# A change to a kernel

A Trainium2 kernel in raw Bass. Each change is traced through the code before it is run; then its result is given, and at the end why.

## The inputs

From the reference program:

~~~python
kernel_name = 'mk_gps_d2_gnn_r16_dc8b11'
~~~

The reference program's inputs, by name, type and shape:

~~~text
x: float32 [6250, 256]
src: int32 [106250]
dst: int32 [106250]
edge_attr_4: float32 [106250, 4]
edge_attr_8: float32 [106250, 8]
node_vec1: float32 [6250, 1]
L0_gnn_W: float32 [256, 256]
L0_gnn_att_src: float32 [4, 64]
L0_gnn_att_dst: float32 [4, 64]
L0_gnn_bias: float32 [256]
L0_mix_w_qkv: float32 [256, 768]
L0_mix_b_qkv: float32 [768]
L0_mix_kln_g: float32 [32]
L0_mix_kln_b: float32 [32]
L0_mix_vln_g: float32 [32]
L0_mix_vln_b: float32 [32]
L0_mix_w1: float32 [256, 256]
L0_mix_b1: float32 [256]
L0_mix_w2: float32 [256, 256]
L0_mix_b2: float32 [256]
L0_ffn_Wr: float32 [256, 8]
L0_ffn_br: float32 [8]
L0_ffn_W1: float32 [8, 256, 512]
L0_ffn_b1: float32 [8, 512]
L0_ffn_W2: float32 [8, 512, 256]
L0_ffn_b2: float32 [8, 256]
L0_ffn_gamma: float32 [256]
L0_ffn_beta: float32 [256]
L1_gnn_sc_w0: float32 [64, 64]
L1_gnn_sc_w1: float32 [64, 64]
L1_gnn_lin1_w0: float32 [64, 64]
L1_gnn_lin1_w1: float32 [64, 64]
L1_gnn_fc_w1: float32 [8, 64]
L1_gnn_fc_w2: float32 [64, 256]
L1_gnn_lin2_w00: float32 [64, 64]
L1_gnn_lin2_w01: float32 [64, 64]
L1_gnn_lin2_w10: float32 [64, 64]
L1_gnn_lin2_w11: float32 [64, 64]
L1_mix_Wqkv: float32 [1536, 256]
L1_mix_Wout: float32 [256, 512]
L1_mix_bout: float32 [256]
L1_ffn_attention_mask: float32 [8, 1, 1, 256]
L1_ffn_wr: float32 [256, 1]
L1_ffn_br: float32 [1]
L1_ffn_w1: float32 [256, 1024]
L1_ffn_b1: float32 [1024]
L1_ffn_w2: float32 [1024, 256]
L1_ffn_b2: float32 [256]
~~~

## The kernel

This version passes the check below. Parts that the changes do not touch are left out, as marked.

~~~python
from contextlib import ExitStack, contextmanager
import concourse.bass as bass
from concourse import mybir
F32 = mybir.dt.float32
I32 = mybir.dt.int32
BF16 = mybir.dt.bfloat16
U32 = mybir.dt.uint32
U16 = mybir.dt.uint16
ALU = mybir.AluOpType
ACT = mybir.ActivationFunctionType
AX = mybir.AxisListType
N = 6250
# ... lines 13 to 19 left out
GT = 5
# ... lines 21 to 34 left out
T1 = SUB * ST
GE1 = P * T1
# ... lines 37 to 89 left out
def hold(eng, sem, value):
    eng.wait_ge(sem, value)
    eng.nop(nofuse=True)
# ... lines 93 to 114 left out
def front0(env, acc, den, iota, adst_all):
# ... lines 116 to 120 left out
    with ExitStack() as ctx:
# ... lines 122 to 144 left out
        s_w, s_dst, s_src, s_mm, s_row, s_dp, s_tb, s_zp = (
# ... lines 146 to 152 left out
        with nc.Block() as block:
            @block.sync
            def _(sp):
# ... lines 156 to 176 left out
                def step(u, s, lo, hi):
# ... lines 178 to 182 left out
                    elif lo == 9:
# ... lines 184 to 231 left out
            def _(v):
# ... lines 233 to 260 left out
                def relative():
                    nc.vector.tensor_copy(dstT[:, 0:FULL * GT], dstI[:, 0:FULL * GT])
                    nc.vector.tensor_copy(dstT[0:TAIL, FULL * GT:ETILES], dstI[0:TAIL, FULL * GT:ETILES])
                    v.wait_ge(s_row, 1)
# ... lines 265 to 353 left out
            def _(pe):
# ... lines 355 to 363 left out
                def products(u, s, lo):
                    pe.wait_ge(s_xnT, u + 1)
                    for t in range(2):
                        if lo >= 1:
                            pe.wait_ge(s_hrow, 2 * u + t - 1)
                        for k in range(2):
                            last = nc.tensor.matmul(pH[0:R, t, 0:C + 8], xnT[:, s % 4, k, t * R:t * R + R], wga[:, k, :],
                                                    start=k == 0, stop=k == 1)
                        last.then_inc(s_h, 1)
                def ranges():
                    pe.wait_ge(s_mm, 1)
                    for i in range(2):
                        to = pR[:, GROUPS * i:GROUPS * i + GROUPS]
                        nc.tensor.matmul(to[:, 0:FULL], ones[0:QB, :], gdiag[:, i, :, :].rearrange("q b n -> q (b n)"),
                                         start=True, stop=True)
                        last = nc.tensor.matmul(to[:, FULL:GROUPS], ones[0:1, :], gmt[:, i:i + 1], start=True, stop=True)
                    last.then_inc(s_row, 1)
                def step(u, s, lo, hi):
                    if lo == 7:
                        ranges()
                    transposes(u, s % 2, lo)
                    if lo == 1:
                        pe.wait_ge(s_wga, 1)
                    if lo >= 1:
                        products(u - 1, (s - 1) % 4, lo - 1)
                    if lo == CHUNKS - 1:
                        products(u, s, lo)
                chunks_unrolled(pe, step)
def window_loop(env, iotaW, one_pass, dma_sems, groups, sems, width, bases):
    nc, baseI, spanI = env["nc"], env["baseI"], env["spanI"]
    span = nc.values_load(spanI[0:1, 0:1], min_val=0, max_val=N - 1)
    with nc.Fori(0, span + 1, width):
        one_pass()
        with nc.Block() as block:
            @block.vector
            def _(v):
                nc.vector.tensor_scalar(iotaW, iotaW, float(width), None, ALU.add)
                nc.vector.tensor_scalar(baseI[:, 0:bases], baseI[:, 0:bases], float(width), float(N), ALU.add, ALU.min)
                v.drain()
            @block.gpsimd
            def _(pool):
                nc.gpsimd.inc_swdge_sem(dma_sems, [16 * groups] * len(dma_sems), mode="sub")
                clear(pool, sems)
def one_hots(nc, env, iota, out, g):
    return nc.vector.tensor_tensor(
        out=out, in0=iota.unsqueeze(1).broadcast_to([P, GT, W]),
        in1=env["dstRel"][:, bass.ds(g * GT, GT)].unsqueeze(2).broadcast_to([P, GT, W]), op=ALU.is_equal)
def component_columns(t, k, h):
    n = 2 * k + h
    return t[:, 0:64] if n == 0 else t[:, 63 + n:252 + n + 1:3]
def edges0(env, acc, den, pI, adst_all):
    nc, a, sem, ident, ones = (env[k] for k in ("nc", "a", "sem", "ident", "ones"))
    srcI, baseI, g0, g0b = env["srcI"], env["baseI"], env["g0"], env["g0b"]
    pself = env["pself"]
    HD = 32
    LATE = SLOTS * (CHUNKS + 1)
    KEYS = [LATE + i for i in (2, 3, 6, 7, 8, 9)]
    with ExitStack() as ctx:
        sb = lambda n, s, d=F32: ctx.enter_context(nc.sbuf_tensor("e0_" + n, s, d))
        pb = lambda n, s: ctx.enter_context(nc.psum_tensor("e0_" + n, s, F32))
        ix = sb("ix", [P, SLOTS, GT], I32)
        rows = sb("rows", [P, SLOTS, GT, TAB0])
        dw = sb("dw", [W, SLOTS, 3 * H0], BF16)
        oh = sb("oh", [P, SLOTS, GT, W])
        ohT = sb("ohT", [W, 2, GT, P], BF16)
        ee = sb("ee", [P, 6, GT, H0])
        lg = sb("lg", [P, GT, H0])
        p = sb("p", [P, 3, GT, D0])
        ohp = sb("ohp", [P, 3, GT, H0, W])
        wkv = env["wkv0"][:, :].rearrange("p (k n) -> p k n", k=3)
        xk = sb("xk", [128, 2, CH])
        sq = sb("sq", [R, 2 * C])
        kvb = sb("kvb", [R, 2 * C])
        ss, sd, ri = (sb(n, [R, 2, 16]) for n in ("ss", "sd", "ri"))
        kvn = sb("kvn", [R, 2, 4, 129])
        epst = sb("epst", [128, 1])
        pT = pb("pT", [128, 1024])
        pE = pb("pE", [P, 512])
        pU = pb("pU", [128, 2, 512])
        pKV, pS = pb("pKV", [128, 512]), pb("pS", [128, 512])
        iota = pI[:, 0:W]
        eq = pI[:, W:W + GT * W].rearrange("p (j n) -> p j n", n=W)
        s_row = env["s_rows"][0:GT]
        LAG = 2
        s_dw = [sem(f"e0_dw{i}") for i in range(SLOTS)]
        s_ix, s_oh, s_T, s_ohT, s_E, s_lg, s_ed, s_p, s_ohp, s_acc, s_add = (
            sem("e0_" + n) for n in ("ix", "oh", "T", "ohT", "E", "logits", "exponents", "p", "weighted", "acc", "added"))
        s_xk, s_kv, s_sq, s_ss, s_sd, s_kvn, s_ks = (
            sem("kv_" + n) for n in ("x", "products", "squares", "sums", "deviations", "normalized", "added"))
        s_eq = sem("e0_equal")
        s_qw, s_wq, s_ld = sem("kv_weights"), sem("kv_prepared"), sem("ahead_inputs")
        s_bp, s_kvb, s_pb = sem("kv_bias_product"), sem("kv_bias_copied"), sem("kv_bias_placed")
        wqkv = sb("wqkv", [128, 3, 3 * C])
        cm = sb("cm", [128, 3, 8])
        amax, am1, amr, amb = sb("amax", [R, H0]), sb("am1", [H0, 1]), sb("amr", [1, H0]), sb("amb", [128, H0])
        dtab, g_ = sb("dtab", [R, TILES, H0]), sb("g_", [R, TILES, H0])
        w1 = sb("w1", [128, 2, C])
        b1c, bqc, gv = (sb(n, [128, 2]) for n in ("b1c", "bqc", "gv"))
        gk = sb("gk", [128, 2, HD])
        wk1 = env["wk1"][:, :].rearrange("p (b n) -> p b n", b=2)
        turned1 = sb("turned1", [128, 2, 512])
        centre = sb("centre", [128, 128])
        ksum, sv = sb("ksum", [128, 2]), sb("sv", [128, 2])
        wqT = env["wkv0"][:, 0:2 * C].rearrange("p (g n) -> p g n", g=2)
        wq = env["wkv0"][:, 2 * C:4 * C].rearrange("p (k n) -> p k n", k=2)
        m1 = wqkv[:, 0, 0:2 * C].rearrange("p (g n) -> p g n", g=2)
        kdiag, dcol = (wqkv[:, 1, C * i:C * i + C].rearrange("p (g n) -> p g n", g=2) for i in range(2))
        sA, kvT = (wqkv[:, 2, C * i:C * i + C].rearrange("p (g n) -> p g n", g=2) for i in range(2))
        s_fw = sem("fold_weights")
        s_f = {k: sem("fold_" + k) for k in ("wq", "qt", "qtc", "kd", "d", "dc", "kvT", "m", "mc", "g", "gc")}
        blank = sb("blank", [8 * T1, T1 // 2 * P])
        s_blank, s_zd, s_ew, s_kw, s_wo, s_t1, s_tc1 = (
            sem("ahead_" + n) for n in ("blank", "zeros", "weights", "key_weights", "out_weights", "turned", "copied"))
        s_td1 = [sem(f"ahead_stored{i}") for i in range(2)]
        s_am, s_amT, s_am1, s_amr, s_amrc, s_amb, s_gb = (
            sem("tab_" + n) for n in ("max", "T", "max1", "row", "row_copied", "broadcast", "self"))
        def one_pass():
            with nc.Block() as block:
                @block.gpsimd
                def _(pool):
                    def step(g, s, lo, hi, k):
                        if lo < SLOTS:
                            at = srcI[:, g * GT:(g + 1) * GT]
                        else:
# ... lines 488 to 497 stand in the diff
                              .then_inc(s_row[j], 16)
                    blocks(pool, step)
                @block.sync
                def _(sp):
                    def tables():
                        sp.dma_start(wqkv[:, 0:2, :], a["L0_mix_w_qkv"].rearrange("(k p) n -> p k n", p=128))\
                          .then_inc(s_qw, 16)
                        sp.dma_start(wqkv[:, 2, :], a["L0_mix_b_qkv"].rearrange("(o n) -> o n", o=1)
                                     .broadcast_to([128, 3 * C])).then_inc(s_qw, 16)
                    def turned_ahead():
                        for b in range(2):
                            sp.dma_start(wk1[:, b, :].rearrange("p (i k) -> p i k", i=4),
                                         a["L1_mix_Wqkv"].rearrange("(i p) k -> p i k", p=128)[:, 4 + 4 * b:8 + 4 * b, :])\
                              .then_inc(s_kw, 16)
                    def blanks():
                        sp.wait_ge(s_blank, 1)
                        sp.dma_start(env["ew1_d"].rearrange("p k c -> p (k c)"), blank[:, :]).then_inc(s_zd, 16)
                    def fold_weights():
                        sp.dma_start(w1[:, :, :], a["L0_mix_w1"].rearrange("(k p) n -> p k n", p=128)).then_inc(s_fw, 16)
                        sp.dma_start(b1c[:, :], a["L0_mix_b1"].rearrange("(k p) -> p k", p=128)).then_inc(s_fw, 16)
                        sp.dma_start(gk[:, 0, :], a["L0_mix_kln_g"].rearrange("(o d) -> o d", o=1).broadcast_to([128, HD]))\
                          .then_inc(s_fw, 16)
                        sp.dma_start(gk[:, 1, :], a["L0_mix_kln_b"].rearrange("(o d) -> o d", o=1).broadcast_to([128, HD]))\
                          .then_inc(s_fw, 16)
                        for h in range(4):
                            for i, n in enumerate(("L0_mix_vln_g", "L0_mix_vln_b")):
                                sp.dma_start(gv[HD * h:HD * (h + 1), i:i + 1], a[n].rearrange("(d o) -> d o", o=1))\
                                  .then_inc(s_fw, 16)
                    def query_biases():
                        bq = a["L0_mix_b_qkv"].rearrange("(h s d o) -> h s d o", s=3, d=HD, o=1)
                        for h in range(8):
                            sp.dma_start(bqc[HD * (h % 4):HD * (h % 4 + 1), h // 4:h // 4 + 1], bq[h, 0]).then_inc(s_fw, 16)
                    def edge_mlp():
                        sp.wait_ge(s_zd, 16)
                        for j in range(T1):
                            sp.dma_start(env["ew1_d"][8 * j:8 * j + 8, j // 2, 64 * (j % 2):64 * (j % 2) + 64],
                                         a["L1_gnn_fc_w1"]).then_inc(s_ew, 16)
                        for r in range(2):
                            for i, b in enumerate((0, 3, 2, 1)):
                                sp.dma_start(env["ew2_d"][64 * r:64 * r + 64, 64 * i:64 * i + 64],
                                             a["L1_gnn_fc_w2"][:, 64 * b:64 * b + 64]).then_inc(s_ew, 16)
                    def next_stages():
                        w2, crow = env["b0_w2"], env["b0_crow"]
                        sp.dma_start(w2[:, :, :], a["L0_mix_w2"].rearrange("(k p) n -> p k n", p=128)).then_inc(s_ew, 16)
                        sp.dma_start(crow[:, 2, :], row_bc(a["L0_gnn_bias"], 3)).then_inc(s_ew, 16)
                        sp.dma_start(crow[:, 3, :], row_bc(a["L0_mix_b2"], 3)).then_inc(s_ew, 16)
                        wr, br, gam = env["m_wr"], env["m_br"], env["m_gam"]
                        sp.dma_start(wr[:, :, :], a["L0_ffn_Wr"].rearrange("(k p) n -> p k n", p=128)).then_inc(s_ew, 16)
                        sp.dma_start(br[:, :], row_bc(a["L0_ffn_br"], 1)).then_inc(s_ew, 16)
                        sp.dma_start(gam[0:R, 0, :], row_bc(a["L0_ffn_gamma"], R)).then_inc(s_ew, 16)
                        sp.dma_start(gam[0:R, 1, :], row_bc(a["L0_ffn_beta"], R)).then_inc(s_ew, 16)
                    def output_inputs():
                        cv = env["chunk_view"]
                        sp.wait_ge(s_t1, 6)
                        sp.wait_ge(s_f["g"], 1)
                        for u, (xt, ht, xnT) in enumerate(first_inputs(env)):
                            rows_dma(sp, xt, cv(env["x_in"])[u], s_ld)
                            rows_dma(sp, ht, cv(env["tab0"])[u], s_ld)
                            sp.dma_start(xnT, env["xnT_d"][0][:, :, u * CH:u * CH + CH]).then_inc(s_ld, 16)
                        sp.wait_ge(s_ld, 160)
                    def ahead(lo, hi):
                        if lo == SLOTS - 1:
                            blanks()
                            turned_ahead()
                        if lo == LATE:
                            query_biases()
                        if lo == LATE + 1:
                            fold_weights()
                        if lo == LATE + 2:
                            edge_mlp()
                        if lo == LATE + 3:
                            next_stages()
                        if lo == GROUPS - 1:
                            for i in range(2):
                                sp.wait_ge(s_td1[i], 48)
                            output_inputs()
                            sp.wait_ge(s_ew, 16 * (T1 + 8 + 7))
                    def step(g, s, lo, hi, k):
                        if lo == 1:
                            tables()
# ... lines 578 to 641 left out
                def _(v):
# ... lines 643 to 699 left out
                    def exponents(g, s, lo):
                        for j in range(GT):
                            v.wait_ge(s_row[j], 16 * (g + 1))
# ... lines 703 to 841 left out
                def _(pe):
# ... lines 843 to 876 left out
                    def key_weights(n):
# ... lines 878 to 880 left out
                        elif n == 2:
# ... lines 882 to 988 left out
        window_loop(env, iota, one_pass, s_row, GROUPS,
# ... lines 990 to 1001 left out
def back0(env, acc, den):
# ... lines 1003 to 1006 left out
    with ExitStack() as ctx:
# ... lines 1008 to 1038 left out
        def loaded(eng, u, q, lo):
            if q >= 2:
                eng.wait_ge(s_ld[q], (u // 4 + 1) * 80)
            elif lo >= 2:
# ... lines 1043 to 1291 left out
def ffn0(env, z):
# ... lines 1293 to 1296 left out
    with ExitStack() as ctx:
# ... lines 1298 to 1328 left out
        dstT, dstI, gB = part(P, SLOTS1 * T1), part(P, SLOTS1 * T1).bitcast(I32), part(P, SLOTS1 * SUB)
# ... lines 1330 to 1342 left out
        s_dst, s_src, s_mm, s_gd, s_row = (sem("m_" + n) for n in ("dst", "src", "minmax", "range", "range_rows"))
# ... lines 1344 to 1351 left out
        with nc.Block() as block:
            @block.sync
            def _(sp):
# ... lines 1355 to 1369 left out
                def ranges_back():
                    sp.wait_ge(s_gd, 32)
                    sp.dma_start(grow[:, :, :], gd.rearrange("(o i) g -> o i g", o=1)).then_inc(s_row, 16)
                    sp.dma_start(gB[:, :], gd[0:1, :].broadcast_to([P, SLOTS1 * SUB])).then_inc(s_row, 16)
# ... lines 1374 to 1408 left out
                def step(u, s, lo, hi):
# ... lines 1410 to 1412 left out
                    if lo == 0:
# ... lines 1414 to 1419 left out
                        sp.dma_start(srcI[:, 0:SLOTS1 * T1], a["src_tiles1"]).then_inc(s_src, 16)
# ... lines 1421 to 1503 left out
            def _(v):
# ... lines 1505 to 1548 left out
                def relative():
                    v.wait_ge(s_row, 32)
                    nc.vector.tensor_copy(env["baseI"][:, :], grow[:, 0, :])
                    nc.vector.tensor_tensor(out=sp_[:, :], in0=grow[:, 1, :], in1=grow[:, 0, :], op=ALU.subtract)
                    nc.vector.tensor_tensor(out=dstRel[:, 0:SLOTS1 * T1].rearrange("p (g j) -> p g j", j=ST),
# ... lines 1554 to 1558 left out
                    nc.vector.memset(dstRel[:, FULL1 * T1:FULL1 * T1 + whole * ST], -1.0)
                    nc.vector.memset(dstRel[0:part, FULL1 * T1 + whole * ST:FULL1 * T1 + whole * ST + ST], -1.0)
# ... lines 1561 to 1660 left out
                            last.then_inc(s_H, 1)
                def output(u, s, lo):
                    if lo >= 1:
                        pe.wait_ge(s_Or, u)
                    for t in range(2):
                        for f in range(NF):
                            if t == 0 and f % 2 == 0:
                                pe.wait_ge(s_g, NF // 2 * u + f // 2 + 1)
                            last = nc.tensor.matmul(pO[:, t * C:(t + 1) * C], hT[:, s % 2, f, t * R:t * R + R], w2[:, f, :],
                                                    start=f == 0, stop=f == NF - 1)
                    last.then_inc(s_O, 1)
                def turn(u, s, lo):
                    pe.wait_ge(s_xn2, u + 1)
                    if lo >= 1:
                        pe.wait_ge(s_xT, u)
                    for k in range(2):
                        for t in range(2):
                            last = nc.tensor.transpose(pT[:, k * CH + t * R:k * CH + t * R + R],
                                                       xn2[:, s, t, 128 * k:128 * k + 128], ident[0:R, 0:R])
                    last.then_inc(s_T, 1)
                def rows(u, s, lo):
                    pe.wait_ge(s_xT, u + 1)
                    if lo >= 1:
                        pe.wait_ge(s_row2, u)
                    else:
                        pe.wait_ge(s_lins, 1)
                    for t in range(2):
                        for k in range(2):
                            last = nc.tensor.matmul(pY[:, t * C + 128 * k:t * C + 128 * k + 128], xT[:, s, k, t * R:t * R + R],
                                                    lin[:, k, :], start=True, stop=True)
                    last.then_inc(s_Y, 1)
                def step(u, s, lo, hi):
                    if lo == 0:
                        hidden(0, 0, 0)
                    if hi <= CHUNKS - 2:
                        hidden(u + 1, (s + 1) % 4, lo + 1)
                    if lo == 0:
                        pe.wait_ge(s_ws, 1)
                    output(u, s, lo)
                    if lo >= 1:
                        turn(u - 1, (s + 1) % 2, lo - 1)
                    if lo >= 2:
                        rows(u - 2, s % 2, lo - 2)
                    if lo == CHUNKS - 1:
                        turn(u, s % 2, lo)
                        rows(u - 1, (s + 1) % 2, lo)
                        rows(u, s % 2, lo)
                sweep(pe, CHUNKS, step, 4)
def edges1(env, z):
    nc, a, sem, ident = (env[k] for k in ("nc", "a", "sem", "ident"))
    srcI, baseI = env["srcI"], env["baseI"]
    PAIRS = T1 // 2
    QW = SUB * W1
    HID = 512
    with ExitStack() as ctx:
        sb = lambda n, s, d=F32: ctx.enter_context(nc.sbuf_tensor("e1_" + n, s, d))
        pb = lambda n, s: ctx.enter_context(nc.psum_tensor("e1_" + n, s, F32))
        ix = sb("ix", [P, PER, T1], I32)
        rows = sb("rows", [P, PER, T1, C])
        edges = sb("edges", [P, PER, 12 * T1])
        es, ea = (edges[:, :, n * T1:m * T1].rearrange("p s (j f) -> p s j f", f=m - n) for n, m in ((0, 8), (8, 12)))
        esT = sb("esT", [8 * T1, 2, P])
        w1, w2 = env["e1_w1"], env["e1_w2"]
        hT = sb("hT", [128, 2, PAIRS, P])
        oh = sb("oh", [P, 2, T1, 4, W1])
        msg = sb("msg", [P, 2, T1, 8, 64])
        us = sb("us", [QW, 512])
        wkv = sb("wkv", [128, 2, 2 * HID])
        xk = env["m_gam"][:, :, 0:CH]
        kc, vc = (env[n][:, :].rearrange("p (i c) -> p i c", i=2) for n in ("keys", "values"))
        small = env["pself"][:, :, :].rearrange("p t h -> p (t h)")
        ssk, ssv, ab, sd, ri = (small[:, TILES + 16 * i:TILES + 16 * i + 16].rearrange("p (t h) -> p t h", t=2) for i in range(5))
        ta = small[:, TILES + 80:TILES + 88]
        pH = pb("pH", [128, 512])
        pT = pH[0:8 * T1, P * PAIRS:P * (PAIRS + 1)]
        pW, pU, pKV, pS = pb("pW", [P, 4, 512]), pb("pU", [128, 512]), pb("pKV", [128, 512]), pb("pS", [128, 512])
        iota = pW[:, 3, C:C + W1]
        eq = pW[:, 3, C + W1:C + W1 + T1 * W1].rearrange("p (j n) -> p j n", n=W1)
        woT = wkv[:, 0, :].rearrange("p (g c) -> p g c", g=4)
        wq = wkv[:, 1, :].rearrange("p (g c) -> p g c", g=4)
        dT = vc[:, 0, :].rearrange("p (g d) -> p g d", g=4)
        m1 = kc[:, :, :].rearrange("p i c -> p (i c)").rearrange("p (g c) -> p g c", g=4)
        s_row = env["s_rows"][0:T1]
        LAG = 2
        s_es = [sem(f"e1_es{i}") for i in range(PER)]
        s_ix, s_T, s_esT, s_F, s_h, s_W, s_msg, s_eq, s_oh, s_acc, s_us, s_flip, s_add = (
            sem("e1_" + n) for n in ("ix", "T", "esT", "F", "silu", "W", "msg", "equal", "oh", "acc", "copied", "flip",
                                     "added"))
        s_wk, s_xk, s_kv, s_read, s_ab, s_sd, s_ri, s_vs, s_gram, s_cp = (
            sem("k1_" + n) for n in ("weights", "x", "products", "read", "squares", "deviations", "scales", "scaled",
                                     "gram", "kept"))
        s_wf, s_dT, s_M, s_m1, s_G, s_wl = (sem("g1_" + n) for n in ("weights", "masked", "M", "m1", "G", "later"))
        def region(i):
            n = 2 * (i % 2)
            return pW[:, n:n + 2, C * (i // 2):C * (i // 2) + C]
        def in_chunks(hi):
            return hi < LAST
        def behind_chunk(lo):
            return PER <= lo < LAST + PER
        def one_pass():
            with nc.Block() as block:
                @block.gpsimd
                def _(pool):
                    def step(g, r, lo, hi, c):
                        if lo < PER:
                            at = srcI[:, g * T1:(g + 1) * T1]
                        else:
# ... lines 1768 to 1777 stand in the diff
                              .then_inc(s_row[j], 16)
                    turns(pool, step)
                @block.sync
                def _(sp):
                    def chunk(c):
                        sp.dma_start(xk[:, :, :], env["xnT_d"][2][:, :, bass.ds(c * CH, CH)]).then_inc(s_xk, 16)
                    def step(g, r, lo, hi, c):
                        s = r % PER
                        if lo >= PER:
                            sp.wait_ge(s_T, g - PER + 1)
                            sp.wait_ge(s_oh, g - PER + 1)
                        sp.dma_start(edges[:, s, :], a["edge_tiles1"][g]).then_inc(s_es[s], 16)
                        if lo == 1:
                            chunk(0)
                            sp.dma_start(wkv[:, :, :], env["wkv1_d"]).then_inc(s_wk, 16)
                        if in_chunks(hi) and lo >= PER and s == 3:
                            sp.wait_ge(s_kv, 4 * c)
                            chunk(c)
                        if lo == LAST + 1:
                            sp.wait_ge(s_kv, 4 * CHUNKS)
                            sp.dma_start(woT, env["woT1_d"]).then_inc(s_wf, 16)
                            sp.dma_start(wq, a["L1_mix_Wqkv"].rearrange("(i p) k -> p i k", p=128)[:, 0:4, :])\
                              .then_inc(s_wf, 16)
                            sp.dma_start(env["b1_wr"], a["L1_ffn_wr"].rearrange("k o -> o k").broadcast_to([R, C]))\
                              .then_inc(s_wl, 16)
                        if lo == GROUPS1 - 1:
                            sp.wait_ge(s_G, 1)
                            for u, (xt, xnT) in enumerate(second_inputs(env)):
                                rows_dma(sp, xt, env["chunk_view"](env["x_d"][1])[u], s_wl)
                                sp.dma_start(xnT, env["xnT_d"][2][:, :, u * CH:u * CH + CH]).then_inc(s_wl, 16)
                            sp.wait_ge(s_wl, 16 * 7)
                    turns(sp, step)
                @block.scalar
                def _(act):
                    def stage(g, s, lo):
                        if lo >= PER:
                            hold(act, s_msg, PAIRS * (g - PER + 1))
                            nc.scalar.copy(ix[:, s, :], srcI[:, bass.ds(g * T1, T1)]).then_inc(s_ix, 1)
                    def attributes(g, s, lo):
                        if lo >= 2:
                            hold(act, s_F, g - 1)
                        hold(act, s_T, g + 1)
                        nc.scalar.copy(esT[:, s % 2, :], pT).then_inc(s_esT, 1)
                    def silu(g, s, lo):
                        if lo >= 2:
                            hold(act, s_W, PAIRS * (g - 1))
                        hold(act, s_F, g + 1)
                        nc.scalar.activation(hT[:, s % 2, :, :],
                                             pH[:, 0:128 * PAIRS].rearrange("p (i e) -> p i e", e=128)[:, :, 0:P],
                                             ACT.Silu, scale=8.0 ** -0.5).then_inc(s_h, 1)
                    def copied(g, lo):
                        if lo >= 1:
                            hold(act, s_flip, g)
                        hold(act, s_acc, g + 1)
                        nc.scalar.copy(us[:, :], pU[0:QW, :]).then_inc(s_us, 1)
                    def squares(c, n, lo):
                        t, b = n // 2, n % 2
                        if lo >= PER:
                            hold(act, s_gram, 2 * c - 1 + t)
                        hold(act, s_kv, 4 * c + n + 1)
                        nc.scalar.copy((kc, vc)[b][0:R, t, :], pKV[0:R, :]).then_inc(s_cp, 1)
                        act.wait_ge(s_cp, 4 * c + n + 1)
                        for h in range(8):
                            head = pKV[0:R, 64 * h:64 * h + 64]
                            last = nc.scalar.activation(head, head, ACT.Square, accum_out=(ssk, ssv)[b][:, t, h:h + 1])
                        last.then_inc(s_read, 1)
                    def root(c, t):
                        hold(act, s_ab, 2 * c + t + 1)
                        nc.scalar.activation(sd[:, t, :], ab[:, t, :], ACT.Sqrt).then_inc(s_sd, 1)
                    def scaled(c, t):
                        hold(act, s_ri, 2 * c + t + 1)
                        hold(act, s_read, 4 * c + 2 * t + 2)
                        for h in range(8):
                            last = nc.scalar.activation(vc[0:R, t, 64 * h:64 * h + 64], vc[0:R, t, 64 * h:64 * h + 64],
                                                        ACT.Copy, scale=ri[:, t, h:h + 1])
                        last.then_inc(s_vs, 1)
                    def step(g, r, lo, hi, c):
                        q = r % PER
                        if lo == 0:
                            nc.scalar.activation(ta[0:1, 0:1], env["ones"][0:1, 0:1], ACT.Silu)
# ... lines 1858 to 1889 left out
                def _(v):
# ... lines 1891 to 1909 left out
                    def step(g, r, lo, hi, c):
# ... lines 1911 to 1916 left out
                        nc.vector.tensor_tensor(
                            out=eq, in0=iota.unsqueeze(1).broadcast_to([P, T1, W1]),
                            in1=env["dstRel"][:, bass.ds(g * T1, T1)].unsqueeze(2).broadcast_to([P, T1, W1]),
# ... lines 1920 to 1924 left out
                        nc.vector.tensor_tensor(
                            out=oh[:, s, :, :, :], in0=eq.unsqueeze(2).broadcast_to([P, T1, 4, W1]),
                            in1=ea[:, q, :, :].unsqueeze(3).broadcast_to([P, T1, 4, W1]), op=ALU.mult).then_inc(s_oh, 1)
                        bases = []
                        for i in range(PAIRS):
# ... lines 1930 to 1932 left out
                            for j in (2 * i, 2 * i + 1):
                                v.wait_ge(s_row[j], 16 * (g + 1))
# ... lines 1935 to 1968 left out
                def _(pe):
                    def front(g, s, lo, c):
# ... lines 1971 to 1973 left out
                        nc.tensor.transpose(pT, edges[:, s, 0:8 * T1], ident[:, :])\
# ... lines 1975 to 1981 left out
                    def second(g, r, lo, i):
# ... lines 1983 to 1986 left out
                        elif i == 1:
# ... lines 1988 to 2090 left out
        window_loop(env, env["iotaW"][:, :], one_pass, s_row, GROUPS1,
# ... lines 2092 to 2097 left out
def back1(env, z):
# ... lines 2099 to 2102 left out
    with ExitStack() as ctx:
# ... lines 2104 to 2121 left out
        def loaded(eng, u, q, lo):
            if q == 2:
                eng.wait_ge(s_ld[q], (u // 3 + 1) * 48)
            elif lo >= 2:
# ... lines 2126 to 2282 left out
        onesB, before, beforeB = sb("onesB", [R, R], BF16), sb("before", [R, 2, R]), sb("beforeB", [R, 2, R], BF16)
# ... lines 2284 to 2643 left out
def gps_kernel(nc, a, out):
# ... lines 2645 to 2648 left out
    with nc.allow_non_contiguous_dma(reason="bias columns and rows of a strided weight"), ExitStack() as ctx:
        sb = lambda n, s, d=F32: ctx.enter_context(nc.sbuf_tensor(n, s, d))
        env = dict(
# ... lines 2652 to 2659 left out
            ew1_d=dram("edge_w1", (8 * T1, T1 // 2, P)),
# ... lines 2661 to 2668 left out
            srcI=sb("src", [P, max(ETILES, SLOTS1 * T1)], I32),
            dstRel=sb("dst_rel", [P, max(ETILES, SLOTS1 * T1)]),
            baseI=sb("base", [1, SLOTS1 * SUB], I32),
            iotaI=sb("iota_i", [P, W], I32), iotaW=sb("iota", [P, W]))
        env["s_rows"] = [ctx.enter_context(nc.semaphore(f"edge_rows{i}")) for i in range(max(GT, T1, 6))]
# ... lines 2674 to 2700 left out
        with ExitStack() as second:
            z = second.enter_context(nc.sbuf_tensor("sum1", [128, 4, NPAD], F32))
            for name, shape in (("b1_sc", [128, 2, 128]), ("b1_lin2", [128, 2, 64]),
                                ("e1_w1", [8 * T1, T1 // 2, 128]), ("e1_w2", [128, C]),
# ... lines 2705 to 2718 left out
def tiles1(index):
# ... lines 2720 to 2722 left out
    return slots.transpose(2, 0, 1, 3).reshape(P, SLOTS1 * T1)
# ... lines 2724 to 2750 left out
~~~

## The check

Each version is built for the chip and then run in the instruction-level simulator with its race detector on. The run must end, and the outputs must be finite and agree with the reference within bounds. A version can fail by a data race, a semaphore race, a deadlock, NaN or inf, wrong values, a read of memory that it has not written, or a refusal by the build. The simulator fills memory that was never written with NaN and refuses most reads of bytes that still belong to an earlier tile.

## Change 1, to the kernel above

~~~diff
--- before.py
+++ after.py
@@ -488,10 +488,8 @@
                             at = ix[:, s, :]
                             hold(pool, s_ix, g - SLOTS + 1)
                         for j in range(GT):
-                            if j >= LAG:
-                                hold(pool, s_row[j - LAG], 16 * (g + 1))
-                            elif lo >= 1:
-                                hold(pool, s_row[GT - LAG + j], 16 * g)
+                            if j == 0 and lo >= 1:
+                                hold(pool, s_row[GT - LAG], 16 * g)
                             nc.gpsimd.indirect_dma_start(
                                 out=rows[:, s, j, :], out_offset=None, in_=env["tab0"],
                                 in_offset=bass.IndirectOffsetOnAxis(ap=at[:, j:j + 1], axis=0))\
@@ -1768,10 +1766,8 @@
                             at = ix[:, r % PER, :]
                             hold(pool, s_ix, g - PER + 1)
                         for j in range(T1):
-                            if j >= LAG:
-                                hold(pool, s_row[j - LAG], 16 * (g + 1))
-                            elif lo >= 1:
-                                hold(pool, s_row[T1 - LAG + j], 16 * g)
+                            if j == 0 and lo >= 1:
+                                hold(pool, s_row[T1 - LAG], 16 * g)
                             nc.gpsimd.indirect_dma_start(
                                 out=rows[:, r % PER, j, :], out_offset=None, in_=env["tab1"],
                                 in_offset=bass.IndirectOffsetOnAxis(ap=at[:, j:j + 1], axis=0))\
~~~

### Trace

1. Hunk 1 is in `edges0`, gpsimd `step`. The per-`j` waits on `s_row[j - LAG]` and `s_row[GT - LAG + j]` become one wait per group, at `j == 0`, on `s_row[GT - LAG]`. It touches semaphores `s_row[0..4]`, the gathers into `rows[:, s, j, :]` and the index reads through `at`. Hunk 2 is the same in `edges1`, with `T1`, `PER`, `rows[:, r % PER, j, :]` and `tab1`. No shape, buffer or operand changes.

2. Hunk 1, indices. `GT = 5` and `LAG = 2`, so the surviving wait is on `s_row[3]` at `16 * g`. `s_row = env["s_rows"][0:GT]` has five entries, so index 3 exists. Each gather still does `.then_inc(s_row[j], 16)`, so after group g is complete every `s_row[j]` is 16(g+1). The waited value is reachable: group g-1's gather 3 is issued before group g starts. No cycle comes from this wait.

3. The old order by hand. In group 0, j=2 waits `s_row[0] >= 16`, j=3 waits `s_row[1] >= 16`, j=4 waits `s_row[2] >= 16`. In group 1, j=0 waits `s_row[3] >= 16` and j=1 waits `s_row[4] >= 16`. Each semaphore had therefore received its full 16 before the next gather using it was issued. At most two gathers were in flight, always on different semaphores.

4. The new order by hand. Group 0 issues gathers 0 to 4 with no wait among them. Group 1 waits only `s_row[3] >= 16`, then issues gathers 0 to 4. Nothing printed on the pool queue establishes that `s_row[0]`, `s_row[1]`, `s_row[2]` or `s_row[4]` reached 16. Middle trip g=10: the wait is `s_row[3] >= 160`, and gather 0 of group 10 (raising `s_row[0]` from 160 to 176) can be in flight beside gather 0 of group 9 (raising it from 144 to 160). The last group behaves the same way.

5. Question: does completion of gather 3 imply completion of gathers 0 to 2? The Trainium skill, in its DMA page, says that DMAs through one engine are not ordered in their writes and nothing orders the sixteen engines. It also describes the increment as a strongly ordered write that follows every earlier write of that same engine. A full 16 on `s_row[3]`, if all sixteen engines post, could on that wording cover the earlier gathers 0, 1, 2. It cannot cover gather 4, which was issued after gather 3.

6. Take gather 4 alone. In group 0 it adds 16 to `s_row[4]`. Group 1's gather 4 adds 16 more, with only `s_row[3] >= 16` between them. The vector engine runs `for j in range(GT): v.wait_ge(s_row[j], 16 * (g + 1))`; for g=0, j=4 it needs 16. Suppose ten engines have finished group 0's gather and six of those have finished group 1's: the count is 16 while six engines' shares of `rows[:, 0, 4, :]` are missing. The wait is met by a mixture of increments. The same DMA page names this hazard for two DMAs in flight on one semaphore.

7. Could another wait order the two? For `lo >= SLOTS`, `hold(pool, s_ix, g - SLOTS + 1)` waits for the staging of group g's own indices, which does not reach group g-1. For `lo < SLOTS` the pool reads `srcI` directly with no such wait, so group 1 at lo=1 has only the surviving hold if `SLOTS` exceeds 1. `SLOTS` is not printed, but `KEYS` and the `lo == SLOTS - 1` / `lo == 1` branches imply a multi-slot ring. The suspicion is not closed.

8. Hunk 2. The value of `T1 = SUB * ST` is unprinted; `PAIRS = T1 // 2` and `region(i)` use several tiles. The wait is on `s_row[T1 - 2]`; `s_row[T1 - 1]` is the uncovered last gather. The vector waits `v.wait_ge(s_row[j], 16 * (g + 1))`. The stage at `s == 3` with `s = r % PER` shows `PER >= 4`, so `s_ix` orders only group g-4 or older. The fault repeats here with certainty of at least four groups in the ring.

9. Slot reuse in `edges1`: scalar waits `hold(act, s_msg, PAIRS * (g - PER + 1))` before rewriting `ix`, and pool waits `s_ix` before gathering. That orders the old reads of `rows` if the row waits themselves are sound; no separate overwrite is introduced.

10. Outstanding descriptors grow from two gathers to as many as GT+1 or so (gather 4 of the previous group plus five). The skill's hang page warns of too many descriptors for the Pool carveout, but gives no count for one gather, so overflow is possible and unproved.

11. End of pass: `inc_swdge_sem(... mode="sub")` subtracts `16 * groups` in a later Block, after the vector's last-group waits for the full totals, so the reset stays balanced.

12. Ranking: first, the semaphore race on `s_row[4]` between groups 0 and 1 in `edges0`, present on every schedule as a missing order; the data race on `rows` is its consequence. The `edges1` copy comes later; ring overflow is only possible. The forecast is a refusal by the race detector over the semaphore.

Verdict before the run: it fails with a semaphore race (chance of passing: 10 in 100).

### Result

The version failed with a semaphore race.

~~~text
SemaphoreRace: DVE (I-3046) waits for semaphore $104 edge_rows4 >= 16, which can be met by Pool (I-1693) (incremented it to 16) and also by Pool (I-1710) (incremented it to 32): on hardware the wait may pass after either.
~~~

## Trying a fix

Step 6 found it. The `DVE` wait on `edge_rows4` for 16 is `s_row[4]` of a first group; I-1693 is that group's last gather, I-1710, reaching 32, the next group's. The hold must name the last gather, also in `edges1`, keeping one hold per group.

~~~diff
--- before.py
+++ after.py
@@ -490,5 +490,5 @@
                         for j in range(GT):
                             if j == 0 and lo >= 1:
-                                hold(pool, s_row[GT - LAG], 16 * g)
+                                hold(pool, s_row[GT - 1], 16 * g)
                             nc.gpsimd.indirect_dma_start(
                                 out=rows[:, s, j, :], out_offset=None, in_=env["tab0"],
@@ -1768,5 +1768,5 @@
                         for j in range(T1):
                             if j == 0 and lo >= 1:
-                                hold(pool, s_row[T1 - LAG], 16 * g)
+                                hold(pool, s_row[T1 - 1], 16 * g)
                             nc.gpsimd.indirect_dma_start(
                                 out=rows[:, r % PER, j, :], out_offset=None, in_=env["tab1"],
~~~

The last gather's full 16 is now counted before the next group's gathers. Its sixteen strongly ordered increments follow those of the earlier gathers on each engine, and the message accuses `edge_rows4`, not a semaphore before the old hold, which suggests that the check accepts this. All group g-1 increments precede group g then. The risk is a detector that orders only the named semaphore; ring overflow is less likely, with at most one group outstanding. Chance of passing: 82 in 100.

The patched version passed the check.

The run confirms that one hold per group on the last gather satisfies the check; it was not run on a chip. The patch cures the fault and gives up the overlap of gather `GT - 1` or `T1 - 1` with the next group. "The hold must name the last gather" is too strong: a hold on `s_row[j]` before each gather would also do. No run tested the `edges1` hunk alone.

## Why change 1 failed

The deciding rule is in the DMA page of the Trainium skill: with two DMAs in flight on one semaphore, a full count does not show that the first has landed. Before the change, `hold(pool, s_row[GT - LAG + j], 16 * g)` at `j == 1` waited for the previous group's last gather. A chip could be harmed too: the page reports stale partitions on trn2 from this pattern in one test program.

The trace in hindsight. The cause was reached, and step 6 decided it.

Step 4 is false in "gather 0 of group 10 ... can be in flight beside gather 0 of group 9". The hold of 160 on `s_row[3]` means that all sixteen engines posted for group 9's gather 3. SWDGE always posts from all sixteen, and each increment follows that engine's earlier writes, so gather 0 had landed. The same holds for gathers 1 and 2, so step 4 is also false where it says that nothing printed on the pool queue establishes the full counts of `s_row[0]`, `s_row[1]` and `s_row[2]`; for `s_row[4]` it is right. Step 5 says this only conditionally. The patched version rests on the same order, with the last gather in place of gather 3, and the check accepted it.

Step 7 rested on the unprinted `SLOTS`; the message settles that doubt. Step 10's overflow stays open for its six gathers. The patched version has at most five outstanding in `edges0`; for `edges1` the count is at most `T1`, whose value is not printed. The `edges1` copy in step 8 is not named by the message.

To carry over. When waits between DMAs that share per-index semaphores are thinned, check for every index that the issuing queue has seen the previous full count, or a count ordered after it, before the next increment is issued. Look first at the indices issued after the one still waited on.
